# A change to a kernel

A Trainium2 kernel in raw Bass. Each change is traced through the code before it is run; then its result is given, and at the end why.

## The inputs

From the reference program:

~~~python
kernel_name = 'mk_xattn_ffn_d2_seqx_r4_0dbe17'
~~~

The reference program's inputs, by name, type and shape:

~~~text
x: float32 [8, 256, 512]
ctx_2048: float32 [8, 256, 512]
mask_SxS2_bc0: bool [256, 256]
mask_BxS2_bk0: bool [8, 256]
L0_xattn_Wq: float32 [512, 512]
L0_xattn_bq: float32 [512]
L0_xattn_Wk: float32 [128, 512]
L0_xattn_bk: float32 [128]
L0_xattn_Wv: float32 [128, 512]
L0_xattn_bv: float32 [128]
L0_xattn_Wo: float32 [512, 512]
L0_xattn_bo: float32 [512]
L0_ffn_w1: float32 [2048, 512]
L0_ffn_g1: float32 [512]
L0_ffn_w2: float32 [2048, 512]
L0_ffn_g2: float32 [512]
L0_ffn_w3: float32 [512, 2048]
L0_ffn_g3: float32 [2048]
L1_xattn_gamma: float32 []
L1_ffn_w_gate_up: float32 [4096, 512]
L1_ffn_w_down: float32 [512, 2048]
~~~

## The kernel

This version passes the check below. Parts that the changes do not touch are left out, as marked.

~~~python
from contextlib import ExitStack
from itertools import islice
import concourse.bass as bass
from concourse import mybir
ALU = mybir.AluOpType
ACT = mybir.ActivationFunctionType
AX = mybir.AxisListType
F32 = mybir.dt.float32
BF16 = mybir.dt.bfloat16
U8 = mybir.dt.uint8
P = 128
BATCH, SEQ, D = 8, 256, 512
TOKENS = BATCH * SEQ
DC = D // P
ST = SEQ // P
HEADS, GROUPS, HD = 32, 8, 16
SHARE = HEADS // GROUPS
# ... lines 18 to 26 left out
DMA = 16
QJ = 4
# ... lines 29 to 34 left out
def need(engine, semaphore, value):
    if isinstance(value, int) and value <= 0:
        return
    engine.wait_ge(semaphore, value)
# ... lines 39 to 49 left out
def build_masked_attention(nc, io, keep, x_in, x_out):
# ... lines 51 to 59 left out
    MAXES = (0, 0, 2, 2, 3, 3, 3, 3)
    with ExitStack() as ctx:
        sb = lambda name, shape, dt: ctx.enter_context(nc.sbuf_tensor(name, shape, dt))
        ones_row = sb("ones_row", [P, P], BF16)
        xz = sb("a_xz", [P, ST, D], F32)
        xr = sb("a_xr", [P, ST, D], F32)
# ... lines 66 to 73 left out
        c_hi = sb("a_ctx_hi", [P, DC, SEQ], BF16)
        c_lo = sb("a_ctx_lo", [P, DC, SEQ], BF16)
        k_hi = sb("a_k_hi", [P, SEQ], BF16)
        k_lo = sb("a_k_lo", [P, SEQ], BF16)
# ... lines 78 to 98 stand in the diff
        m2 = sb("a_max_split", [P, 2, MU, QJ], BF16)
        m_t = sb("a_max_t", [2 * MU, QJ * P], BF16)
        tern = sb("a_tern_stage", [P, 2, 3, TU], F32)
        part = sb("a_abs_sums", [P, ROUNDS, 3], F32)
        tot = sb("a_abs_total", [P, 3], F32)
# ... lines 104 to 116 stand in the diff
        stage = keep["w123t"][:].rearrange("p j n -> p (j n)").bitcast(F32)[:, 0:W]
        wcol, at = {}, 0
        for name, n in PARTS:
# ... lines 120 to 126 left out
        block = ctx.enter_context(nc.Block())
# ... lines 128 to 136 left out
        def _(sp):
            def inputs(n):
                need(sp, s["zt_done"], n)
                for j in range(QJ):
                    sp.dma_start(place(xz, j), rows(x_in, n, j)).then_inc(s["xz_loaded"], DMA)
                need(sp, s["ctx_split"], 2 * n)
                sp.dma_start(cf[:], io["ctx_t"][:, n * SEQ:(n + 1) * SEQ].rearrange("(c p) t -> p c t", p=P))\
                    .then_inc(s["ctx_loaded"], DMA)
            def stack(n):
# ... lines 146 to 153 left out
                for half in range(2):
# ... lines 155 to 159 left out
                    if half == 0:
                        sp.wait_ge(s["k_out"], (n + 1) * 3 * DMA)
                        sp.dma_start(ks[par][R_HI:R_PAD].rearrange("p j g t -> p j (g t)"),
                                     io["k_scr"].rearrange("a p g t -> (a p) (g t)").rearrange("p (o n) -> p o n", o=1)
                                     .broadcast_to([3 * HD, QJ, GROUPS * SEQ])).then_inc(stacked[par], DMA)
                        sp.dma_start(ks[par][R_PAD:R_PAD + 1].rearrange("p j g t -> p j (g t)"),
                                     io["pad_rows"][n:n + 1, :].rearrange("p (o n) -> p o n", o=1)
                                     .broadcast_to([1, QJ, GROUPS * SEQ])).then_inc(stacked[par], DMA)
# ... lines 168 to 170 left out
            def shift(m):
                sp.wait_ge(s["mt_copied"], m + 1)
                need(sp, s["shift_loaded"], m * DMA)
                sp.dma_start(io["m_scr"], m_t[:]).then_inc(s["mt_out"], DMA)
                sp.wait_ge(s["mt_out"], (m + 1) * DMA)
                sp.dma_start(qs[m % 2][R_SHIFT:R_SHIFT + 2].rearrange("a h t -> a (h t)"),
                             io["m_scr"].rearrange("(a n) t -> a (n t)", a=2)).then_inc(s["shift_loaded"], DMA)
# ... lines 178 to 182 left out
            sp.dma_start(mask_u8, io["mask_qk"].rearrange("(i j) k -> i j k", j=QJ)).then_inc(s["masks_in"], DMA)
            sp.dma_start(stage[:, cols["wq"]].rearrange("p (c n) -> p c n", c=DC),
                         io["wq"].rearrange("(c p) n -> p c n", p=P)).then_inc(s["wq"], DMA)
            sp.dma_start(keep["bq"][:], io["bq"]).then_inc(s["c_loaded"], DMA)
            sp.dma_start(keep["bk"][:], io["bk"].rearrange("(p o) -> p o", o=1)).then_inc(s["c_loaded"], DMA)
            for t in range(ST):
                sp.dma_start(keep["bv"][:, t, :], io["bv"].partition_broadcast(P)).then_inc(s["c_loaded"], DMA)
            sp.dma_start(keep["bo"][:], io["bo"].partition_broadcast(P)).then_inc(s["c_loaded"], DMA)
            inputs(1)
            sp.wait_ge(s["constants"], 4)
            sp.dma_start(io["pad_rows"], pad_bias.rearrange("b g k -> b (g k)")).then_inc(s["pad_out"], DMA)
            sp.wait_ge(s["pad_out"], DMA)
            stack(0)
            sp.dma_start(stage[:, cols["wo"]].rearrange("p (c n) -> p c n", c=DC),
                         io["wo"].rearrange("(c p) n -> p c n", p=P)).then_inc(s["wo"], DMA)
# ... lines 198 to 200 left out
            for b in range(BATCH):
# ... lines 202 to 204 left out
                for j in range(QJ):
                    sp.dma_start(place(xr, j), rows(x_in, b, j)).then_inc(s["xr_loaded"], DMA)
# ... lines 207 to 210 left out
                for j in range(QJ):
                    sp.wait_ge(s["x_updated"], ST * b + j // (QJ // ST) + 1)
                    sp.dma_start(rows(x_out, b, j), place(xr, j)).then_inc(s["stored"], DMA)
            sp.wait_ge(s["stored"], BATCH * QJ * DMA)
        @block.gpsimd
        def _(pool):
            g = nc.gpsimd
            g.memset(keep["ident_bf"][:], 0.0).then_inc(s["ident"], 1)
            g.memset(keep["ident"][:], 0.0).then_inc(s["ident"], 1)
            pool.wait_ge(s["ident"], 2)
            for m in (keep["ident_bf"], keep["ident"]):
                g.affine_select(out=m[:], in_=m[:], compare_op=ALU.not_equal, fill=1.0, base=0,
                                pattern=[[-1, P]], channel_multiplier=1).then_inc(s["ident"], 1)
            g.memset(keep["half"][:], -0.5).then_inc(s["ident"], 1)
            pool.wait_ge(s["ident"], 5)
            def inputs(n):
                pool.wait_ge(s["ctx_loaded"], (n + 1) * DMA)
                need(pool, s["kv_proj"], n)
                g.tensor_copy(c_hi[:], cf[:]).then_inc(s["ctx_split"], 1)
                pool.wait_ge(s["ctx_split"], 2 * n + 1)
                g.tensor_tensor(c_lo[:], cf[:], c_hi[:], ALU.subtract).then_inc(s["ctx_split"], 1)
            def scales(n):
                pool.wait_ge(s["stats_done"], 2 * ST * (n + 1))
                need(pool, s["z_ready"], ST * n)
                g.tensor_scalar(ve[:], mv[:, :, 1], LN_EPS, None, ALU.add).then_inc(s["rstd_done"], 1)
                pool.wait_ge(s["rstd_done"], 2 * n + 1)
                g.tensor_tensor(rstd[:], ve[:], keep["half"][:, 0:ST], ALU.pow).then_inc(s["rstd_done"], 1)
                pool.wait_ge(s["rstd_done"], 2 * n + 2)
# ... lines 239 to 257 stand in the diff
            g.memset(keep["round"][:], ROUND).then_inc(s["ident"], 1)
# ... lines 259 to 278 stand in the diff
                name = ORDER[i]
                act.wait_ge(s[name], DMA)
                act.activation(keep["w_hi"][:, cols[name]], stage[:, cols[name]], ACT.Copy).then_inc(s["w_hi"], 1)
            def normalise(n):
                act.wait_ge(s["shift_done"], ST * (n + 1))
                act.wait_ge(s["xz_loaded"], (n + 1) * QJ * DMA)
                need(act, s["zt_done"], n)
                for t in range(ST):
# ... lines 287 to 316 stand in the diff
                    act.wait_ge(s["kv_proj"], n + 1)
                    need(act, s["k_out"], n * 3 * DMA)
                    act.activation(k_hi[:], X[:, 0, 0:SEQ], ACT.Identity, bias=keep["bk"][:]).then_inc(s["k_hi"], 1)
                if b is not None:
                    out_high(b, DC - 1)
                if n == 0:
                    normalise(1)
# ... lines 324 to 332 left out
            def load_piece(r):
                if r < 2 * ROUNDS:
                    need(act, s["tern_used"], 3 * (r - 1))
                    column = (r % ROUNDS) * TU
                    act.dma_start(tern[:, r % 2], io["w123"].rearrange("p (j n) -> p j n", j=3)[:, :, column:column + TU])\
                        .then_inc(s["tern_loaded"], DMA)
            def third(r, j):
                act.wait_ge(s["tern_loaded"], (r + 1) * DMA)
# ... lines 341 to 348 left out
            def exponentials(b, e):
                g = e // 2
                need(act, s["pv_done"], GROUPS * b + g - 1)
                for jj in range(2):
                    u = 2 * e + jj
                    act.wait_ge(s["score_units"], 4 * GROUPS * b + u + 1)
                    act.activation(pr[:, e % 4, :, jj * P:(jj + 1) * P].rearrange("p r (a i) -> p a r i", a=2),
                                   B[:, u % 2, :].rearrange("p (a r i) -> p a r i", a=2, r=SHARE), ACT.Exp,
                                   scale=HD ** -0.5).then_inc(s["exp_done"], 1)
# ... lines 358 to 366 stand in the diff
                    for k in behind[1:]:
# ... lines 368 to 375 stand in the diff
            split_weight(2)
            load_piece(0)
            project(0, None, None)
# ... lines 379 to 381 left out
            exponentials(0, 0)
            exponentials(0, 1)
            for b in range(BATCH):
                attend(b)
                project(b + 2 if b + 2 < BATCH else None, b + 1 if b + 1 < BATCH else None, b)
# ... lines 387 to 394 left out
        def _(dve):
            v = nc.vector
            def inputs(n):
                dve.wait_ge(s["xz_loaded"], (n + 1) * QJ * DMA)
                need(dve, s["shift_done"], ST * n)
                need(dve, s["z_ready"], ST * n)
                for t in range(ST):
                    v.bn_stats(bn[:, t, :], xz[:, t, :]).then_inc(s["stats_done"], 1)
                for t in range(ST):
                    dve.wait_ge(s["stats_done"], 2 * ST * n + ST + t)
                    v.bn_aggr(mv[:, t, :], bn[:, t, :]).then_inc(s["stats_done"], 1)
            def split_weight(i):
                name = ORDER[i]
# ... lines 408 to 428 stand in the diff
                    for c in range(2):
                        k = 2 * half + c
                        last = v.scalar_tensor_tensor(out=q_lo[:, half, :, c, :],
                                                      in0=X[:, 1 - half, c * SEQ:(c + 1) * SEQ].rearrange("p (j i) -> p j i", j=QJ),
                                                      scalar=keep["bq"][:, k:k + 1], in1=q_hi[:, half, :, c, :],
                                                      op0=ALU.add, op1=ALU.subtract)
# ... lines 435 to 447 stand in the diff
                    dve.wait_ge(s["k_hi"], n + 1)
# ... lines 449 to 465 stand in the diff
                    constants()
                if n is not None:
                    queries_low(n)
                if b is not None:
                    dve.wait_ge(s["bo_added"], ST * (b + 1))
                    for t in range(ST):
                        dve.wait_ge(s["o_proj"], ST * b + t + 1)
                        v.tensor_tensor(xr[:, t, :], X[:, 2 + t, :], xr[:, t, :], ALU.add).then_inc(s["x_updated"], 1)
            def reduce_unit(n, u):
                dve.wait_ge(s["max_units"], MU * n + u + 1)
                v.tensor_reduce(negm[:, u, :], X[:, 2 * (u % 2):2 * (u % 2) + 2, :].rearrange("p a (j k) -> p (a j) k", k=SEQ),
                                AX.X, ALU.max, negate=True).then_inc(s["max_done"], 1)
            def split_max(n):
                dve.wait_ge(s["max_done"], MU * (n + 1))
                v.tensor_scalar(nanm[:], negm[:], -0.1 * MASKED, 3e38, ALU.is_gt, ALU.mult).then_inc(s["m_fix"], 1)
                dve.wait_ge(s["m_fix"], 2 * n + 1)
                v.scalar_tensor_tensor(out=fixm[:], in0=nanm[:], scalar=10.0, in1=negm[:], op0=ALU.mult,
                                       op1=ALU.add).then_inc(s["m_fix"], 1)
                dve.wait_ge(s["m_fix"], 2 * n + 2)
                need(dve, s["mt_done"], n)
                v.tensor_copy(m2[:, 0], fixm[:]).then_inc(s["m_split"], 1)
                dve.wait_ge(s["m_split"], 2 * n + 1)
                v.tensor_tensor(m2[:, 1], fixm[:], m2[:, 0], ALU.subtract).then_inc(s["m_split"], 1)
# ... lines 489 to 505 stand in the diff
                            v.tensor_scalar(keep["w123t"][:, j, (r - ROUNDS) * TU:(r - ROUNDS + 1) * TU], tern[:, r % 2, j, :],
                                            ROUND, ROUND, ALU.add, ALU.subtract).then_inc(s["tern_used"], 1)
                if more:
                    split_max(b + 1)
                if b == TOTAL_AT:
                    dve.wait_ge(s["tern_used"], 3 * ROUNDS)
                    v.tensor_reduce(tot[:], part[:].rearrange("p r j -> p j r"), AX.X, ALU.add).then_inc(s["total"], 1)
                    dve.wait_ge(s["total"], 2)
                    v.tensor_scalar(sc[:, 0, :], TOT, 1.0 / (D * FF), None, ALU.mult).then_inc(s["total"], 1)
# ... lines 515 to 538 left out
            def constants():
                dve.wait_ge(s["constants"], 5)
                v.tensor_copy(ks[0][0:QI], mask_b.rearrange("p j (o k) -> p j o k", o=1)
                              .broadcast_to([QI, QJ, GROUPS, SEQ])).then_inc(s["constants"], 1)
# ... lines 543 to 551 left out
            v.tensor_scalar(pad_bias, pad_u8.rearrange("b (o k) -> b o k", o=1).broadcast_to([BATCH, GROUPS, SEQ]),
                            MASKED, None, ALU.mult).then_inc(s["constants"], 1)
            split_weight(0)
            split_weight(1)
            v.tensor_scalar(mask_b, mask_u8, MASKED, None, ALU.mult).then_inc(s["constants"], 1)
            dve.wait_ge(s["ident"], 3)
            v.tensor_copy(qs[0][0:QI].rearrange("p h (j i) -> p (h j) i", i=QI),
                          keep["ident_bf"][0:QI, 0:QI].rearrange("p (o i) -> p o i", o=1)
                          .broadcast_to([QI, HEADS * QJ, QI])).then_inc(s["constants"], 1)
# ... lines 561 to 566 left out
            for b in range(BATCH):
                attend(b)
                project(b + 2 if b + 2 < BATCH else None, b)
# ... lines 570 to 572 left out
        def _(pe):
            halves = (("w_hi", 0), ("w_hi", 1), ("w_lo", 0))
            def transpose_max(m):
                pe.wait_ge(s["m_split"], 2 * (m + 1))
                for j in range(QJ):
# ... lines 578 to 593 stand in the diff
                    if m is not None:
                        pe.wait_ge(s["max_done"], MU * (m + 1))
                    for t in range(ST):
                        for c in range(DC):
                            dst = X[:, 2 + c // 2, (c % 2) * SEQ + t * P:(c % 2) * SEQ + (t + 1) * P]
# ... lines 599 to 605 stand in the diff
                    pe.wait_ge(s["total"], 1)
                    pe.matmul(TOT, keep["ones"][:], tot[:], start=True, stop=True).then_inc(s["total"], 1)
                    pe.wait_ge(s["total"], 3)
                if n is not None:
# ... lines 610 to 614 left out
                    for k in range(DC):
                        for i, (h, lo) in enumerate(halves):
                            pe.matmul(X[:, 0, 0:SEQ], w[h, "wk"][:, k, :], (c_lo if lo else c_hi)[:, k, :],
                                      start=(k == 0 and i == 0), stop=(k == DC - 1 and i == 2))
                    for t in range(ST):
                        for k in range(DC):
                            for i, (h, lo) in enumerate(halves):
                                last = pe.matmul(X[:, 0, SEQ + t * P:SEQ + (t + 1) * P],
                                                 (c_lo if lo else c_hi)[:, k, t * P:(t + 1) * P], w[h, "wv"][:, k, :],
# ... lines 624 to 630 stand in the diff
                        pe.wait_ge(s["mt_copied"], m + 1)
                    if n == 0:
                        pe.wait_ge(s["w_lo"], 3)
                    for half in range(2):
                        if half:
                            pe.wait_ge(s["v_ready"], n + 1)
# ... lines 637 to 644 left out
                if b is not None:
                    for t in range(ST):
                        if b + 1 < BATCH:
                            first_scores(b + 1, t)
                        if t == 0:
                            pe.wait_ge(s["o_lo"], DC * (b + 1))
                            if b == 0:
                                pe.wait_ge(s["w_lo"], 4)
                            if n is None:
                                pe.wait_ge(s["x_updated"], ST * b)
# ... lines 655 to 659 left out
                        last.then_inc(s["o_proj"], 1)
            def max_unit(n, u):
                par, grp = n % 2, u // 2
                if u == 0:
                    pe.wait_ge(stacked[par], (n // 2 + 1) * 3 * DMA)
                    need(pe, s["x_updated"], ST * (n - 1))
                    if n == 0:
                        pe.wait_ge(s["constants"], 7)
                        pe.wait_ge(s["q_lo"], 4)
                    if n == 1:
                        pe.wait_ge(s["same1"], 2)
                if u >= 2:
                    pe.wait_ge(s["max_done"], MU * n + u - 1)
                for j in range(QJ):
                    last = pe.matmul(X[:, 2 * (u % 2) + j // 2, (j % 2) * SEQ:(j % 2 + 1) * SEQ],
                                     qflat[par][0:K_MAX, 2 * u * SEQ + j * P:2 * u * SEQ + (j + 1) * P],
                                     ks[par][0:K_MAX, j, grp, :], start=True, stop=True)
                last.then_inc(s["max_units"], 1)
            def score_unit(b, e, jj):
                par, grp, kt, u = b % 2, e // 2, e % 2, 2 * e + jj
                queries = qflat[par][0:K_ALL, SHARE * grp * SEQ:SHARE * (grp + 1) * SEQ]\
                    .rearrange("p (c j n) -> p c j n", c=2, j=QJ)
                need(pe, s["exp_done"], 4 * GROUPS * b + u - 1)
                for a in range(2):
                    j = 2 * jj + a
                    last = pe.matmul(B[:, u % 2, a * SEQ:(a + 1) * SEQ], ks[par][0:K_ALL, j, grp, kt * P:(kt + 1) * P],
# ... lines 686 to 705 stand in the diff
                    pe.wait_ge(s["shift_loaded"], (b + 1) * DMA)
                for jj in range(2):
                    score_unit(b, kt, jj)
            def attend(b):
                for g in range(GROUPS):
                    units = list(range(sum(MAXES[:g]), sum(MAXES[:g + 1]))) if b + 1 < BATCH else []
# ... lines 712 to 723 stand in the diff
                    weigh(b, g)
            pe.wait_ge(s["ident"], 5)
            project(0, None, None)
            project(1, None, None)
            for u in range(MU):
                max_unit(0, u)
# ... lines 730 to 732 left out
            for b in range(BATCH):
                attend(b)
                project(b + 2 if b + 2 < BATCH else None, b + 1 if b + 1 < BATCH else None, b)
def build_ternary_ffn(nc, io, keep, x_in, x_out):
# ... lines 737 to 746 left out
    with ExitStack() as ctx:
        sb = lambda name, shape, dt: ctx.enter_context(nc.sbuf_tensor(name, shape, dt))
# ... lines 749 to 782 left out
        s = {n: ctx.enter_context(nc.semaphore("b_" + n)) for n in names}
# ... lines 784 to 791 left out
        def _(sp):
# ... lines 793 to 804 left out
            for t in range(NT):
                sp.wait_ge(s["x_updated"], t + 1)
                sp.dma_start(x_out[t * P:(t + 1) * P, :], xt[:, t % RING, :]).then_inc(s["stored"], DMA)
                if t + RING < NT:
                    sp.wait_ge(s["stored"], (t + 1) * DMA)
                    load(t + RING)
            sp.wait_ge(s["stored"], NT * DMA)
        @block.gpsimd
        def _(pool):
            g = nc.gpsimd
            def x_chain(p):
# ... lines 816 to 833 left out
                spread = [cx[:, k, :].rearrange("p (t o) -> p t o", o=1).broadcast_to([P, 2, 2]) for k in (6, 7)]
# ... lines 835 to 1088 left out
def build_sequence_attention(nc, io, keep, x_in, x_out):
    QT = D // P
    MQ = 4 * QT
    EG = 2 * QT
    RING = 5
    with ExitStack() as ctx:
        sb = lambda name, shape, dt: ctx.enter_context(nc.sbuf_tensor(name, shape, dt))
# ... lines 1096 to 1111 left out
        pr = sb("c_probs", [P, 2, 4, D], F32)
# ... lines 1113 to 1115 left out
        os_sb = sb("c_out_sums", [P, 2, 2, D], F32)
        r16 = sb("c_sums_recip", [P, 16], F32)
        rb = sb("c_recip_rows", [P, D], F32)
# ... lines 1119 to 1121 left out
        OS = ctx.enter_context(nc.psum_tensor("c_psOS", [P, 2, 2, 512], F32))
# ... lines 1123 to 1214 left out
        def _(pool):
# ... lines 1216 to 1220 left out
            def inputs(n):
                need(pool, s["stats_done"], 2 * ST * (n + 1))
                need(pool, s["z_ready"], ST * n)
                g.tensor_scalar(ve[:], mv[:, :, 1], LN_EPS, None, ALU.add).then_inc(s["ve_done"], 1)
                pool.wait_ge(s["ve_done"], 2 * n + 1)
                g.tensor_tensor(rstd[:], ve[:], keep["half"][:, 0:ST], ALU.pow).then_inc(s["ve_done"], 1)
                pool.wait_ge(s["ve_done"], 2 * n + 2)
                for t in range(ST):
                    g.tensor_scalar(nmr[:, t:t + 1], mv[:, t, 0:1], rstd[:, t:t + 1], -1.0, ALU.mult, ALU.mult)\
                        .then_inc(s["rstd_done"], 1)
                pool.wait_ge(s["rstd_done"], ST * (n + 1))
                pool.wait_ge(s["x_loaded"], (n + 1) * DMA)
                need(pool, s["z_lo"], n)
                for t in range(ST):
                    g.tensor_scalar(z[:, t, :], x[:, n % RING, t, :], rstd[:, t:t + 1], nmr[:, t:t + 1], ALU.mult, ALU.add)\
                        .then_inc(s["z_ready"], 1)
# ... lines 1237 to 1248 left out
            def spread(b, quad):
                k = 2 * b + quad
                pool.wait_ge(s["recip_done"], k + 1)
                need(pool, s["recip_turned"], k)
                g.tensor_copy(rb[:].rearrange("p (n r) -> p n r", r=32),
                              r16[:].rearrange("p (n o) -> p n o", o=1).broadcast_to([P, 16, 32]))\
                    .then_inc(s["recip_spread"], 1)
# ... lines 1256 to 1258 left out
                g.tensor_tensor(row, ret[:], row, ALU.add).then_inc(s["x_updated"], 1)
# ... lines 1260 to 1275 left out
        def _(act):
# ... lines 1277 to 1280 left out
            def inputs(n):
                act.wait_ge(s["z_ready"], ST * (n + 1))
                need(act, s["q_out"], n * 2 * DMA)
                act.activation(z_hi[:], z[:], ACT.Copy).then_inc(s["z_hi"], 1)
# ... lines 1285 to 1288 left out
            def exponentials(b, e, shifted=None):
                for j in range(4):
                    if j == 2 and shifted:
                        copy_shift(*shifted)
                    act.wait_ge(s["score_units"], 2 * MQ * b + 4 * e + j + 1)
                    if j == 0:
                        need(act, s["pv_done"], EG * b + e - 1)
                    act.activation(pr[:, e % 2, j, :], B[:, j % 2, :], ACT.Exp, scale=HD1 ** -0.5)\
                        .then_inc(s["exp_done"], 1)
            def results(b, quad):
                act.wait_ge(s["pv_done"], EG * b + QT * (quad + 1))
                need(act, s["ret_done"], 2 * b + quad - 1)
                act.activation(os_sb[:, quad].rearrange("p a n -> p (a n)"), OS[:, quad].rearrange("p a n -> p (a n)"),
                               ACT.Copy).then_inc(s["os_copied"], 1)
# ... lines 1303 to 1328 left out
        def _(dve):
            v = nc.vector
            def inputs(n):
                dve.wait_ge(s["x_loaded"], (n + 1) * DMA)
                need(dve, s["rstd_done"], ST * n)
                for t in range(ST):
                    v.bn_stats(bn[:, t, :], x[:, n % RING, t, :]).then_inc(s["stats_done"], 1)
                for t in range(ST):
                    need(dve, s["stats_done"], ST * 2 * n + ST + t)
                    v.bn_aggr(mv[:, t, :], bn[:, t, :]).then_inc(s["stats_done"], 1)
# ... lines 1339 to 1346 left out
                v.tensor_copy(m2[:, 0, :], negm[:]).then_inc(s["m_split"], 1)
                dve.wait_ge(s["m_split"], 2 * (2 * n + quad) + 1)
                v.tensor_tensor(m2[:, 1, :], negm[:], m2[:, 0, :], ALU.subtract).then_inc(s["m_split"], 1)
            def reciprocals(b, quad):
                k = 2 * b + quad
                dve.wait_ge(s["sums_turned"], k + 1)
                need(dve, s["recip_spread"], k)
                v.reciprocal(r16[:].rearrange("p (a j) -> p a j", a=QT),
                             OS[:, quad, 1, :].rearrange("p (a j r) -> p a j r", a=QT, j=4)[:, :, :, 0])\
                    .then_inc(s["recip_done"], 1)
# ... lines 1357 to 1390 left out
        def _(pe):
# ... lines 1392 to 1404 left out
            def score(b, par, e, j):
# ... lines 1406 to 1408 left out
                head, kt = 4 * (e // QT) + j, e % QT
                pe.matmul(B[:, j % 2, :], ks[par][0:K1 + 2, head, kt * P:(kt + 1) * P], qs[par][0:K1 + 2, head, :],
                          start=True, stop=True).then_inc(s["score_units"], 1)
            def outputs(b, par, e):
                kt = e % QT
# ... lines 1414 to 1420 left out
            def sums(b, e):
                kt = e % QT
# ... lines 1423 to 1428 left out
            def turn_sums(b, quad):
                pe.wait_ge(s["os_copied"], 2 * b + quad + 1)
                for a in range(QT):
                    last = pe.transpose(OS[:, quad, 1, a * P:(a + 1) * P], os_sb[:, quad, 1, a * P:(a + 1) * P], keep["ident"][:])
                last.then_inc(s["sums_turned"], 1)
            def turn_recips(b, quad):
                pe.wait_ge(s["recip_spread"], 2 * b + quad + 1)
                for a in range(QT):
                    last = pe.transpose(OS[:, quad, 1, a * P:(a + 1) * P], rb[:, a * P:(a + 1) * P], keep["ident"][:])
                last.then_inc(s["recip_turned"], 1)
# ... lines 1439 to 1448 left out
            def attend(b, par, n, m):
                pe.wait_ge(s["v_loaded"], (b + 1) * DMA)
                for e in range(EG):
# ... lines 1452 to 1457 left out
                    units = range(max(4 * i - 1, 0), MQ if i == 3 else 4 * i + 3) if n is not None else ()
                    following = (b, par, e + 1) if e + 1 < EG else (n, 1 - par, 0)
                    units = iter(units)
# ... lines 1461 to 1476 left out
def build_gated_ffn(nc, io, keep, x_in, out):
    CT = 4
# ... lines 1479 to 1481 left out
    with ExitStack() as ctx:
        sb = lambda name, shape, dt: ctx.enter_context(nc.sbuf_tensor(name, shape, dt))
        xz = sb("d_xz", [P, CT, D], F32)
        z = sb("d_z", [P, CT, D], F32)
        xr = sb("d_xr", [P, CT, D], F32)
# ... lines 1487 to 1564 left out
        def _(act):
            def transpose(c):
                for k in range(DC):
                    act.wait_ge(s["zt_done"], DC * c + k + 1)
                    act.activation(zt[0][:, k, :], GU[:, k, :], ACT.Copy).then_inc(s["zt_hi"], 1)
# ... lines 1570 to 1573 left out
            def step(c, ahead):
                def high(i):
# ... lines 1576 to 1578 left out
                    act.activation(ht[0][:, i, :], h[:, i % 2, :], ACT.Copy).then_inc(s["h_hi"], 1)
# ... lines 1580 to 1594 left out
        def _(dve):
            v = nc.vector
            def prepare(c):
# ... lines 1598 to 1607 left out
                for t in range(CT):
                    v.tensor_scalar(z[:, t, :], xz[:, t, :], mv[:, t, 0:1], rstd[:, t:t + 1],
                                    ALU.subtract, ALU.mult).then_inc(s["z_ready"], 1)
            def transpose(c):
                for k in range(DC):
                    dve.wait_ge(s["zt_hi"], DC * c + k + 1)
                    v.tensor_tensor(zt[1][:, k, :], GU[:, k, :], zt[0][:, k, :], ALU.subtract).then_inc(s["zt_lo"], 1)
            def step(c, ahead):
                def low(i):
                    dve.wait_ge(s["h_hi"], FC * c + i + 1)
                    v.tensor_tensor(ht[1][:, i, :], h[:, i % 2, :], ht[0][:, i, :], ALU.subtract).then_inc(s["h_lo"], 1)
# ... lines 1619 to 1631 left out
                dve.wait_ge(s["xr_loaded"], (c + 1) * DMA)
                for t in range(CT):
                    dve.wait_ge(s["d_done"], CT * c + t + 1)
                    v.tensor_tensor(xr[:, t, :], DN[:, t, :], xr[:, t, :], ALU.add).then_inc(s["x_updated"], 1)
# ... lines 1636 to 1638 left out
            def transpose(c):
                pe.wait_ge(s["z_ready"], CT * (c + 1))
                need(pe, s["silu_done"], FC * c)
                need(pe, s["h_done"], FC * c)
                for k in range(DC):
                    for t in range(CT):
                        last = pe.transpose(GU[:, k, t * P:(t + 1) * P], z[:, t, k * P:(k + 1) * P], keep["ident"][:])
                    last.then_inc(s["zt_done"], 1)
# ... lines 1647 to 1674 left out
        sb = lambda name, shape, dt: ctx.enter_context(nc.sbuf_tensor(name, shape, dt))
        keep = {
            "ident": sb("ident", [P, P], F32), "ident_bf": sb("ident_bf", [P, P], BF16),
            "ones": sb("ones", [P, P], F32), "half": sb("minus_half", [P, 4], F32),
            "round": sb("round_bias", [P, 1], F32),
            "inv_mean": sb("inv_mean", [P, 3], F32), "level": sb("level", [P, 3], F32),
        }
# ... lines 1682 to 1696 left out
def kernel(**inputs):
    import numpy as np
    import concourse.bacc as bacc
    from concourse.bass_utils import run_bass_kernel_spmd
    def t(a):
        return np.ascontiguousarray(np.asarray(a).T)
    def chunks(a):
# ... lines 1704 to 1711 stand in the diff
        "ctx": np.ascontiguousarray(np.asarray(inputs["ctx_2048"]).reshape(TOKENS, D)),
        "ctx_t": t(np.asarray(inputs["ctx_2048"]).reshape(TOKENS, D)),
# ... lines 1714 to 1720 stand in the diff
        "w_last": np.concatenate([gate_up, chunks(inputs["L1_ffn_w_down"])], axis=1),
        "w123": np.concatenate([chunks(inputs[f"L0_ffn_w{i}"]) for i in (1, 2, 3)], axis=1),
    }
# ... lines 1724 to 1726 left out
    for name, shape, dt in (("pad_rows", (BATCH, GROUPS * SEQ), BF16), ("k_scr", (3, HD, GROUPS, SEQ), BF16),
                            ("q_scr", (3, HD, GROUPS, SHARE * SEQ), BF16), ("m_scr", (4 * GROUPS, 4 * P), BF16),
# ... lines 1729 to 1736 left out
~~~

## The check

Each version is built for the chip and then run in the instruction-level simulator with its race detector on. The run must end, and the outputs must be finite and agree with the reference within bounds. A version can fail by a data race, a semaphore race, a deadlock, NaN or inf, wrong values, a read of memory that it has not written, or a refusal by the build. The simulator fills memory that was never written with NaN and refuses most reads of bytes that still belong to an earlier tile. The race detector takes semaphore waits and drains, with what follows from them, as order. Queue order serves between TensorE's matmuls and transposes, except in the row-tile case below; on another engine it does not order a compute instruction's write after an earlier compute instruction's read, whatever the distance. It also counts as data races, when nothing orders them, two engines on one PSUM bank and 32-partition quadrant, reads included; two matmuls from different row tiles of one tiling mode into one bank and quadrant; and two Pool instructions in which different Q7 cores both read or both write the same 16 partitions, the cores being counted from each operand's start partition. A wait on an engine's compute instruction covers its earlier compute instructions. Most reads of SBUF or PSUM bytes last written under another tensor's name are refused, padding included.

## Change 1, to the kernel above

~~~diff
--- before.py
+++ after.py
@@ -78,21 +78,19 @@
         q_hi = sb("a_q_hi", [P, DC // 2, QJ, 2, QI], BF16)
         q_lo = sb("a_q_lo", [P, DC // 2, QJ, 2, QI], BF16)
         v1 = [sb(f"a_v{i}", [P, ST, GROUPS, 2 * HD], F32) for i in range(2)]
-        one = sb("a_one", [P, 2, 2 * HD], F32)
         qs = [sb(f"a_qs{i}", [P, HEADS, SEQ], BF16) for i in range(2)]
         ks = [sb(f"a_ks{i}", [P, QJ, GROUPS, SEQ], BF16) for i in range(2)]
         pr = sb("a_probs", [P, 4, SHARE, SEQ], F32)
         os_sb = sb("a_out_sums", [P, 2, SEQ], F32)
-        r16 = sb("a_sums_recip", [P, ST, GROUPS], F32)
-        rb = sb("a_recip_rows", [P, ST, P], F32)
-        o_t = sb("a_out_t", [P, DC, SEQ], F32)
+        rq = sb("a_sums_recip", [P, ST, SHARE], F32)
+        o_q = sb("a_out_q", [P, 2, ST, P], F32)
         o_hi = sb("a_out_hi", [P, DC, SEQ], BF16)
         o_lo = sb("a_out_lo", [P, DC, SEQ], BF16)
         spare = pr[:].rearrange("p a r t -> p (a r t)")
         mask_u8 = spare[0:QI, 0:SEQ].bitcast(U8).rearrange("p (j k) -> p j k", j=QJ)
         mask_b = spare[0:QI, SEQ:3 * SEQ].bitcast(BF16).rearrange("p (j k) -> p j k", j=QJ)
         pad_u8 = spare[0:BATCH, 3 * SEQ:3 * SEQ + SEQ // 4].bitcast(U8)
-        pad_bias = o_t[0:BATCH].rearrange("p c t -> p (c t)").bitcast(BF16).rearrange("p (g k) -> p g k", g=GROUPS)
+        pad_bias = spare[0:BATCH, 4 * SEQ:8 * SEQ].bitcast(BF16).rearrange("p (g k) -> p g k", g=GROUPS)
         negm = sb("a_negmax", [P, MU, QJ], F32)
         nanm = sb("a_nanmax", [P, MU, QJ], F32)
         fixm = sb("a_fixmax", [P, MU, QJ], F32)
@@ -104,13 +102,16 @@
         sc = sb("a_scalars", [P, 24, 3], F32)
         X = ctx.enter_context(nc.psum_tensor("a_psX", [P, 4, 512], F32))
         B = ctx.enter_context(nc.psum_tensor("a_psB", [P, 2, 512], F32))
-        OS = ctx.enter_context(nc.psum_tensor("a_psOS", [P, 2, 2, SEQ], F32))
+        OS = ctx.enter_context(nc.psum_tensor("a_psOS", [P, 512], F32))
+        TB = ctx.enter_context(nc.psum_tensor("a_psTB", [P, 2, SEQ], F32))
+        TURNED, BACK = TB[:, 0, :], TB[:, 1, :]
+        by_query = TURNED.rearrange("p (t r d) -> p t r d", t=ST, r=SHARE)
         TOT = X[:, 0, 0:3]
         names = ("wq wk wv wo c_loaded masks_in pad_out ident constants same1 w_hi w_lo "
                  "xz_loaded ctx_loaded xr_loaded stats_done rstd_done shift_done z_ready ctx_split kv_proj "
                  "k_hi k_lo v_ready zt_done zt_hi zt_lo q_proj q_hi q_lo k_out q_out stacked0 stacked1 max_units max_done "
-                 "m_fix m_split mt_done mt_copied mt_out shift_loaded score_units exp_done pv_done os_copied sums_turned "
-                 "recip_done recip_spread recip_turned o_norm o_hi o_lo o_proj x_updated bo_added stored tern_loaded "
+                 "m_fix m_split mt_done mt_copied mt_out shift_loaded score_units exp_done pv_done os_copied turned "
+                 "recip_done o_norm turned_back o_hi o_lo o_proj x_updated bo_added stored tern_loaded "
                  "tern_used tanh_done total scalar_chain").split()
         s = {n: ctx.enter_context(nc.semaphore("a_" + n)) for n in names}
         stacked = [s["stacked0"], s["stacked1"]]
@@ -239,19 +240,10 @@
                 for t in range(ST):
                     g.tensor_scalar(nmr[:, t:t + 1], mv[:, t, 0:1], rstd[:, t:t + 1], -1.0, ALU.mult, ALU.mult)\
                         .then_inc(s["shift_done"], 1)
-            def spread(b, c):
-                k = DC * b + c
-                pool.wait_ge(s["recip_done"], k + 1)
-                need(pool, s["recip_turned"], k)
-                g.tensor_copy(rb[:].rearrange("p t (n d) -> p (t n) d", d=HD),
-                              r16[:].rearrange("p t (n o) -> p (t n) o", o=1).broadcast_to([P, ST * GROUPS, HD]))\
-                    .then_inc(s["recip_spread"], 1)
             scales(0)
             inputs(0)
             for i in range(2):
-                g.memset(v1[i][:], 0.0).then_inc(s["ident"], 1)
-                g.memset(one[:, i, i * HD:(i + 1) * HD], 1.0).then_inc(s["ident"], 1)
-                g.memset(one[:, i, (1 - i) * HD:(2 - i) * HD], 0.0).then_inc(s["ident"], 1)
+                g.memset(v1[i][:], 1.0).then_inc(s["ident"], 1)
             scales(1)
             inputs(1)
             g.memset(keep["ones"][:], 1.0).then_inc(s["ident"], 1)
@@ -259,20 +251,16 @@
             pool.wait_ge(s["constants"], 7)
             g.tensor_copy(ks[1][0:QI], ks[0][0:QI]).then_inc(s["same1"], 1)
             g.tensor_copy(qs[1][0:QI], qs[0][0:QI]).then_inc(s["same1"], 1)
-            pool.wait_ge(s["ident"], 13)
+            pool.wait_ge(s["ident"], 9)
             pool.wait_ge(s["same1"], 2)
             for b in range(BATCH):
-                for c in range(DC):
-                    spread(b, c)
-                    if c == 0 and b + 2 < BATCH:
-                        scales(b + 2)
-                    if c == 1 and b + 2 < BATCH:
-                        inputs(b + 2)
-                    if c == 2:
-                        pool.wait_ge(s["c_loaded"], 5 * DMA)
-                        pool.wait_ge(s["xr_loaded"], (b + 1) * QJ * DMA)
-                        for t in range(ST):
-                            g.tensor_tensor(xr[:, t, :], xr[:, t, :], keep["bo"][:], ALU.add).then_inc(s["bo_added"], 1)
+                if b + 2 < BATCH:
+                    scales(b + 2)
+                    inputs(b + 2)
+                pool.wait_ge(s["c_loaded"], 5 * DMA)
+                pool.wait_ge(s["xr_loaded"], (b + 1) * QJ * DMA)
+                for t in range(ST):
+                    g.tensor_tensor(xr[:, t, :], xr[:, t, :], keep["bo"][:], ALU.add).then_inc(s["bo_added"], 1)
         @block.scalar
         def _(act):
             def split_weight(i):
@@ -287,30 +275,28 @@
                     act.activation(xz[:, t, :], xz[:, t, :], ACT.Identity, scale=rstd[:, t:t + 1], bias=nmr[:, t:t + 1])\
                         .then_inc(s["z_ready"], 1)
             def out_high(b, c):
-                act.wait_ge(s["o_norm"], DC * b + c + 1)
+                act.wait_ge(s["turned_back"], DC * b + c + 1)
                 if c == 0:
                     need(act, s["o_proj"], ST * b)
-                act.activation(o_hi[:, c, :], o_t[:, c, :], ACT.Copy).then_inc(s["o_hi"], 1)
-            def results(b, c):
-                act.wait_ge(s["pv_done"], GROUPS * b + 2 * c + 2)
-                need(act, s["o_norm"], DC * b + c)
-                act.activation(os_sb[:].rearrange("p a t -> p (a t)"), OS[:, c % 2].rearrange("p a t -> p (a t)"), ACT.Copy)\
-                    .then_inc(s["os_copied"], 1)
+                act.activation(o_hi[:, c, :], BACK, ACT.Copy).then_inc(s["o_hi"], 1)
+            def results(b, g):
+                k = GROUPS * b + g
+                act.wait_ge(s["pv_done"], k + 1)
+                need(act, s["turned"], k - 1)
+                act.activation(os_sb[:, g % 2, :], OS[:, 0:SEQ], ACT.Copy).then_inc(s["os_copied"], 1)
             def copy_max(m):
                 act.wait_ge(s["mt_done"], m + 1)
                 need(act, s["mt_out"], m * DMA)
                 act.activation(m_t[:], X[0:2 * MU, 1, :].bitcast(BF16)[:, 0:QJ * P], ACT.Copy).then_inc(s["mt_copied"], 1)
             def project(n, m, b):
                 if b is not None:
-                    results(b, DC - 1)
+                    results(b, GROUPS - 1)
                 if n is not None:
                     act.wait_ge(s["zt_done"], n + 1)
                     act.activation(zt_hi[:], X[:, 2:4, :].rearrange("p a (c t) -> p (a c) t", t=SEQ), ACT.Copy)\
                         .then_inc(s["zt_hi"], 1)
                 if m is not None:
                     copy_max(m)
-                if b is not None:
-                    out_high(b, DC - 2)
                 if n is not None:
                     if n == 0:
                         act.wait_ge(s["c_loaded"], 5 * DMA)
@@ -358,9 +344,10 @@
             def attend(b):
                 for g in range(1, GROUPS):
                     behind = thirds(b, g)
+                    exponentials(b, 2 * g)
+                    results(b, g - 1)
                     if g in (3, 5, 7):
-                        results(b, (g - 3) // 2)
-                    exponentials(b, 2 * g)
+                        out_high(b, (g - 3) // 2)
                     for k in behind[:1]:
                         third(*k)
                     exponentials(b, 2 * g + 1)
@@ -368,8 +355,6 @@
                         third(*k)
                     if g == 6 and b + 2 < BATCH:
                         normalise(b + 2)
-                    if g in (5, 7):
-                        out_high(b, (g - 5) // 2)
             split_weight(0)
             split_weight(1)
             normalise(0)
@@ -408,21 +393,22 @@
                 dve.wait_ge(s["w_hi"], i + 1)
                 v.tensor_tensor(keep["w_lo"][:, cols[name]], stage[:, cols[name]], keep["w_hi"][:, cols[name]],
                                 ALU.subtract).then_inc(s["w_lo"], 1)
-            def reciprocals(b, c):
-                k = DC * b + c
-                dve.wait_ge(s["sums_turned"], k + 1)
-                need(dve, s["recip_spread"], k)
-                v.reciprocal(r16[:], OS[:, c % 2, 1, :].rearrange("p (t n d) -> p t n d", t=ST, n=GROUPS)[:, :, :, 0])\
-                    .then_inc(s["recip_done"], 1)
-            def normalise(b, c):
-                need(dve, s["o_lo"], DC * (b - 1) + c + 1)
-                dve.wait_ge(s["recip_turned"], DC * b + c + 1)
-                v.tensor_tensor(o_t[:, c, :], OS[:, c % 2, 1, :], os_sb[:, 0, :], ALU.mult).then_inc(s["o_norm"], 1)
+            def normalise(b, g):
+                k, c = GROUPS * b + g, g // 2
+                dve.wait_ge(s["turned"], k + 1)
+                v.reciprocal(rq[:], by_query[:, :, :, HD]).then_inc(s["recip_done"], 1)
+                if g % 2 == 0:
+                    need(dve, s["turned_back"], DC * b + c - 1)
+                dve.wait_ge(s["recip_done"], k + 1)
+                v.tensor_tensor(o_q[:, c % 2, :, (g % 2) * P // 2:(g % 2 + 1) * P // 2].rearrange("p t (r d) -> p t r d", d=HD),
+                                by_query[:, :, :, 0:HD],
+                                rq[:].rearrange("p t (r o) -> p t r o", o=1).broadcast_to([P, ST, SHARE, HD]),
+                                ALU.mult).then_inc(s["o_norm"], 1)
             def out_low(b, c):
                 dve.wait_ge(s["o_hi"], DC * b + c + 1)
                 if c == 0:
                     need(dve, s["o_proj"], ST * b)
-                v.tensor_tensor(o_lo[:, c, :], o_t[:, c, :], o_hi[:, c, :], ALU.subtract).then_inc(s["o_lo"], 1)
+                v.tensor_tensor(o_lo[:, c, :], BACK, o_hi[:, c, :], ALU.subtract).then_inc(s["o_lo"], 1)
             def queries_low(n):
                 for half in range(2):
                     dve.wait_ge(s["q_hi"], 2 * n + half + 1)
@@ -435,13 +421,11 @@
                     last.then_inc(s["q_lo"], 1)
             def project(n, b):
                 if b is not None:
-                    reciprocals(b, DC - 1)
+                    normalise(b, GROUPS - 1)
                 if n is not None:
                     dve.wait_ge(s["zt_hi"], n + 1)
                     v.tensor_tensor(zt_lo[:], X[:, 2:4, :].rearrange("p a (c t) -> p (a c) t", t=SEQ), zt_hi[:],
                                     ALU.subtract).then_inc(s["zt_lo"], 1)
-                if b is not None:
-                    out_low(b, DC - 2)
                 if n == 0:
                     split_weight(2)
                 if n is not None:
@@ -449,17 +433,12 @@
                     v.scalar_tensor_tensor(out=k_lo[:], in0=X[:, 0, 0:SEQ], scalar=keep["bk"][:], in1=k_hi[:],
                                            op0=ALU.add, op1=ALU.subtract).then_inc(s["k_lo"], 1)
                     if n < 2:
-                        dve.wait_ge(s["ident"], 11)
+                        dve.wait_ge(s["ident"], 7)
                         dve.wait_ge(s["c_loaded"], 5 * DMA)
-                    for odd in range(2):
-                        for t in range(ST):
-                            last = v.tensor_tensor(
-                                v1[n % 2][:, t, odd::2, odd * HD:(odd + 1) * HD],
-                                X[:, 0, SEQ + t * P:SEQ + (t + 1) * P].rearrange("p (g d) -> p g d", d=HD)[:, odd::2],
-                                keep["bv"][:, t].rearrange("p (g d) -> p g d", d=HD)[:, odd::2], ALU.add)
-                    last.then_inc(s["v_ready"], 1)
+                    v.tensor_tensor(v1[n % 2][:, :, :, 0:HD],
+                                    X[:, 0, SEQ:2 * SEQ].rearrange("p (t g d) -> p t g d", t=ST, d=HD),
+                                    keep["bv"][:].rearrange("p t (g d) -> p t g d", d=HD), ALU.add).then_inc(s["v_ready"], 1)
                 if b is not None:
-                    normalise(b, DC - 1)
                     out_low(b, DC - 1)
                 if n == 0:
                     inputs(1)
@@ -489,17 +468,17 @@
             def attend(b):
                 more = b + 1 < BATCH
                 for g in range(GROUPS):
-                    if more:
-                        for u in range(sum(MAXES[:g]), sum(MAXES[:g + 1])):
-                            reduce_unit(b + 1, u)
-                    if g in (2, 4, 6):
-                        reciprocals(b, g // 2 - 1)
+                    units = list(range(sum(MAXES[:g]), sum(MAXES[:g + 1]))) if more else []
+                    for u in units[:1]:
+                        reduce_unit(b + 1, u)
                     if g in (3, 5, 7):
-                        normalise(b, (g - 3) // 2)
+                        out_low(b, (g - 3) // 2)
+                    for u in units[1:]:
+                        reduce_unit(b + 1, u)
+                    if g >= 1:
+                        normalise(b, g - 1)
                     if g == 3 and b + 2 < BATCH:
                         inputs(b + 2)
-                    if g in (5, 7):
-                        out_low(b, (g - 5) // 2)
                     for r, j in thirds(b, g):
                         if r >= ROUNDS:
                             dve.wait_ge(s["tanh_done"], 3 * (r - ROUNDS) + j + 1)
@@ -578,16 +557,19 @@
                     last = pe.transpose(X[0:2 * MU, 1, :].bitcast(BF16)[:, j * P:(j + 1) * P],
                                         m2[:].rearrange("p a u j -> p (a u) j")[:, :, j], keep["ident_bf"][:])
                 last.then_inc(s["mt_done"], 1)
-            def turn_sums(b, c):
-                pe.wait_ge(s["os_copied"], DC * b + c + 1)
+            def turn(b, g):
+                k = GROUPS * b + g
+                pe.wait_ge(s["os_copied"], k + 1)
+                need(pe, s["o_norm"], k)
+                need(pe, s["o_lo"], DC * b + max(g // 2 - 1, 0) + (g == GROUPS - 1))
                 for t in range(ST):
-                    last = pe.transpose(OS[:, c % 2, 1, t * P:(t + 1) * P], os_sb[:, 1, t * P:(t + 1) * P], keep["ident"][:])
-                last.then_inc(s["sums_turned"], 1)
-            def turn_recips(b, c):
-                pe.wait_ge(s["recip_spread"], DC * b + c + 1)
+                    last = pe.transpose(TURNED[:, t * P:(t + 1) * P], os_sb[:, g % 2, t * P:(t + 1) * P], keep["ident"][:])
+                last.then_inc(s["turned"], 1)
+            def turn_back(b, c):
+                pe.wait_ge(s["o_norm"], GROUPS * b + 2 * c + min(3, GROUPS - 2 * c))
                 for t in range(ST):
-                    last = pe.transpose(OS[:, c % 2, 1, t * P:(t + 1) * P], rb[:, t, :], keep["ident"][:])
-                last.then_inc(s["recip_turned"], 1)
+                    last = pe.transpose(BACK[:, t * P:(t + 1) * P], o_q[:, c % 2, t, :], keep["ident"][:])
+                last.then_inc(s["turned_back"], 1)
             def project(n, m, b):
                 if n is not None:
                     pe.wait_ge(s["z_ready"], ST * (n + 1))
@@ -599,7 +581,7 @@
                             last = pe.transpose(dst, xz[:, t, c * P:(c + 1) * P], keep["ident"][:])
                     last.then_inc(s["zt_done"], 1)
                 if b is not None:
-                    turn_sums(b, DC - 1)
+                    turn(b, GROUPS - 1)
                 if m is not None:
                     transpose_max(m)
                 if b == TOTAL_AT:
@@ -624,7 +606,7 @@
                                                  start=(k == 0 and i == 0), stop=(k == DC - 1 and i == 2))
                     last.then_inc(s["kv_proj"], 1)
                 if b is not None:
-                    turn_recips(b, DC - 1)
+                    turn_back(b, DC - 1)
                 if n is not None:
                     pe.wait_ge(s["zt_lo"], n + 1)
                     if m is not None:
@@ -686,20 +668,13 @@
                                      queries[:, :, j, :], start=True, stop=True)
                 last.then_inc(s["score_units"], 1)
             def weigh(b, grp):
-                par, c = b % 2, grp // 2
-                if grp % 2 == 0:
-                    need(pe, s["o_norm"], DC * b + c - 1)
-                pe.wait_ge(s["exp_done"], 4 * (GROUPS * b + grp + 1))
+                par, k = b % 2, GROUPS * b + grp
+                need(pe, s["os_copied"], k)
+                pe.wait_ge(s["exp_done"], 4 * (k + 1))
                 for kt in range(2):
                     for r in range(SHARE):
-                        pe.matmul(OS[32 * r:32 * r + 32, c % 2, 0, :], v1[par][:, kt, grp, :],
-                                  pr[:, (2 * grp + kt) % 4, r, :], start=(grp % 2 == 0 and kt == 0),
-                                  stop=(grp % 2 == 1 and kt == 1), skip_group_check=True)
-                for kt in range(2):
-                    for r in range(SHARE):
-                        last = pe.matmul(OS[32 * r:32 * r + 32, c % 2, 1, :], one[:, grp % 2, :],
-                                         pr[:, (2 * grp + kt) % 4, r, :], start=False,
-                                         stop=(grp % 2 == 1 and kt == 1), skip_group_check=True)
+                        last = pe.matmul(OS[32 * r:32 * r + 32, 0:SEQ], v1[par][:, kt, grp, :],
+                                         pr[:, (2 * grp + kt) % 4, r, :], start=(kt == 0), stop=(kt == 1))
                 last.then_inc(s["pv_done"], 1)
             def first_scores(b, kt):
                 if kt == 0:
@@ -712,12 +687,14 @@
                     if g + 1 < GROUPS:
                         score_unit(b, 2 * g + 2, 0)
                         score_unit(b, 2 * g + 2, 1)
-                    for u in units:
+                    for u in units[:1]:
                         max_unit(b + 1, u)
-                    if g in (2, 4, 6):
-                        turn_sums(b, g // 2 - 1)
                     if g in (3, 5, 7):
-                        turn_recips(b, (g - 3) // 2)
+                        turn_back(b, (g - 3) // 2)
+                    for u in units[1:]:
+                        max_unit(b + 1, u)
+                    if g >= 1:
+                        turn(b, g - 1)
                     if g + 1 < GROUPS:
                         score_unit(b, 2 * g + 3, 0)
                         score_unit(b, 2 * g + 3, 1)
@@ -1704,8 +1681,6 @@
         a = np.asarray(a).T
         return np.ascontiguousarray(a.reshape(-1, P, a.shape[1]).transpose(1, 0, 2)).reshape(P, -1)
     by_share = np.arange(D).reshape(GROUPS, SHARE, HD).transpose(1, 0, 2).reshape(-1)
-    wo = t(inputs["L0_xattn_Wo"]).reshape(GROUPS // 2, 2, SHARE, HD, D).transpose(0, 2, 1, 3, 4)
-    wo = np.ascontiguousarray(wo).reshape(D, D)
     gate_up = chunks(inputs["L1_ffn_w_gate_up"]).reshape(P, DC, 2, FC, P).transpose(0, 3, 2, 1, 4).reshape(P, -1)
     arrays = {
         "x": np.ascontiguousarray(np.asarray(inputs["x"]).reshape(TOKENS, D)),
@@ -1714,7 +1689,7 @@
         "mask_qk": np.ascontiguousarray(np.asarray(inputs["mask_SxS2_bc0"])),
         "mask_pad": np.ascontiguousarray(np.asarray(inputs["mask_BxS2_bk0"])),
         "wq": np.ascontiguousarray(t(inputs["L0_xattn_Wq"])[:, by_share]), "wk": t(inputs["L0_xattn_Wk"]), "wv": t(inputs["L0_xattn_Wv"]),
-        "wo": wo, "bq": t(np.asarray(inputs["L0_xattn_bq"])[by_share].reshape(DC, P)), "bk": np.asarray(inputs["L0_xattn_bk"]),
+        "wo": t(inputs["L0_xattn_Wo"]), "bq": t(np.asarray(inputs["L0_xattn_bq"])[by_share].reshape(DC, P)), "bk": np.asarray(inputs["L0_xattn_bk"]),
         "bv": np.asarray(inputs["L0_xattn_bv"]), "bo": np.asarray(inputs["L0_xattn_bo"]),
         "g1": np.asarray(inputs["L0_ffn_g1"]), "g2": np.asarray(inputs["L0_ffn_g2"]), "g3": np.asarray(inputs["L0_ffn_g3"]),
         "gamma": np.asarray(inputs["L1_xattn_gamma"]).reshape(1),
~~~

### Trace

1. The diff, hunk by hunk.
 - Hunk 1 drops `one`, `r16`, `rb`, `o_t`. It adds `rq` and `o_q` and moves `pad_bias` into `spare`.
 - Hunk 2 makes `OS` one bank. It adds `TB`, one bank holding `TURNED` and `BACK`, and replaces `sums_turned`, `recip_spread` and `recip_turned` by `turned` and `turned_back`.
 - Hunk 3 removes Pool `spread` and makes `v1` all ones with 2 memsets instead of 6.
 - Hunk 4 changes the Pool wait `ident` 13 to 9 and makes the Pool loop straight.
 - Hunk 5: ACT `out_high` reads `BACK`; `results` runs per group into `os_sb[:, g % 2]`.
 - Hunks 6 and 7 reorder ACT `attend`.
 - Hunk 8: DVE `normalise(b, g)` reads `TURNED` and writes `rq` and `o_q`; `out_low` reads `BACK`.
 - Hunks 9 and 10 change DVE `project`: `ident` wait 11 to 7, and one `v1` write.
 - Hunk 11 reorders DVE `attend`.
 - Hunk 12: PE `turn` and `turn_back` replace `turn_sums` and `turn_recips`.
 - Hunks 13 and 14 change PE `project`.
 - Hunk 15: `weigh` keeps only the V matmuls.
 - Hunk 16 reorders PE `attend`.
 - Hunks 17 and 18 put `wo` in natural row order.

2. Space and layout. PSUM: X 4 banks, B 2, OS 512 fp32 = 1, TB 2 x 256 fp32 = 1, total 8. In SBUF, `r16`, `rb`, `o_t` and `one` go (64 + 1024 + 4096 + 256 bytes), while `rq` (32) and `o_q` (2048) arrive, so it shrinks. `spare` has 4096 fp32; `pad_bias` takes 1024 to 2047, which is 2048 bf16 = 8 x 256. `pad_u8` ends at 832 and `mask_b` at 768, so none overlap.

3. Can `exponentials(0, 1)`, which writes `pr[:, 1]` (fp32 1024 to 2047), overtake the DMA that reads `pad_bias`? SP waits `pad_out` before `stack(0)`, whose completion feeds `stacked[0]`. PE waits for that in `max_unit(0, 0)`, and the score units that ACT waits on come after it. The chain orders them.

4. `ident` counts. Pool reaches 5 after `half`, 7 after two `v1` memsets, 8 after `ones`, 9 after `round`. DVE waits 7 before the first `v1` writes and Pool waits 9. Both agree with the new counts.

5. `weigh`, b=0, grp=0. Column group r writes partitions 32r to 32r+31, columns 0 to 255, with `start` at kt=0. The Trainium skill's PSUM page makes the cleared region bank x quadrant, so the four r groups do not disturb each other. Columns 0 to 15 of each 32 carry V, and 16 to 31 the ones, giving the sum. `need(pe, s["os_copied"], k)` protects OS from the next group.

6. `results(b, g)`: at k=2, `turned >= 1` frees `os_sb[:, 0]`, last read by turn 0. The buffer index matches.

7. `normalise(b, g)`: `by_query[:, :, :, HD]` is the sum column. The product takes one PSUM operand and the SBUF broadcast. `rq` is rewritten only after `turned >= k+1`, and that turn waited `o_norm >= k`, so the earlier product is finished. `o_q[:, c % 2]` is reused at c=2 after `turned_back >= DC*b + 1`, covering c=0. The column index (g%2)*64 + 16r + d with chunk g//2 is feature 64g + 16r + d, which natural-order `wo` expects.

8. `turn_back(b, c)` waits `o_norm >= GROUPS * b + 2 * c + min(3, GROUPS - 2 * c)`. For b=0: c=0 gives 3, c=1 gives 5, c=2 gives 7, c=3 gives 8. Only `normalise` increments `o_norm` in the printed lines, once per group. Chunk 0 itself needs just groups 0 and 1, so 3 asks for `normalise(0, 2)`. Is that one reachable by then?

9. PE `attend(0)` by hand.
 - g=0: scores, no units, no turn, then `weigh(0, 0)`.
 - g=1: `turn(0, 0)` waits `os_copied >= 1`; then `weigh(0, 1)`.
 - g=2: `turn(0, 1)` waits `os_copied >= 2` and `o_norm >= 1`; then `weigh(0, 2)`.
 - g=3: two score units, the first of `units`, then `turn_back(0, 0)`, waiting `o_norm >= 3`. `turn(0, 2)` stands after it: `if g >= 1: turn(b, g - 1)` follows `for u in units[1:]`.
 So `turned` is 2 when PE stops at this wait.

10. DVE `attend(0)`. g=1 runs `normalise(0, 0)` and g=2 runs `normalise(0, 1)`, so `o_norm` = 2. At g=3 it does the first `reduce_unit`, then `out_low(0, 0)`, waiting `o_hi >= 1`. `normalise(0, 2)` comes later in that iteration and itself waits `turned >= 3`.

11. ACT at g=3 runs `exponentials(0, 6)`, `results(0, 2)`, then `out_high(0, 0)`, waiting `turned_back >= 1`. Hence PE waits for `o_norm` 3; that needs `turned` 3, which is behind PE's own wait. A second ring runs `turned_back` to `o_hi` to `out_low` to `normalise(0, 2)` and back to `o_norm`. Could batch 0 be spared by `need`? No: `turn_back` uses a plain `pe.wait_ge` with 3, and no earlier batch has raised `o_norm`. MAXES only decides `units`, which never touch it. Batch 0 stops for ever.

12. Anything earlier on the way? Before g=3 of batch 0, only turns 0 and 1 write TB. Turn 1 waits `o_norm >= 1`, so PE never meets DVE in that bank, and nobody has read `BACK`. OS is handed between PE and ACT by `pv_done` and `os_copied`. The merged `v1` write waits `kv_proj` through `k_hi`, and the memsets by `ident` 7. No earlier fault shows.

13. A further suspicion, were PE to get past: `turn(0, 2)` asks `o_lo >= 0`, hence nothing, while ACT or DVE could be reading `BACK` in the same bank after `turn_back(0, 0)`. That would be a bank conflict between engines. It lies behind the blocked wait and cannot be reached.

14. Pool without `spread`: `scales(2)` waits `stats_done` for batch 2, which DVE issues at g=3 after `normalise(0, 2)`. Pool therefore also stands still, as a consequence.

15. Ranking: the circular wait at `turn_back(0, 0)` is certain on every schedule and met first. The bank conflict on TB lies behind it. The run is expected to stop in batch 0, group 3, with PE, ACT, DVE and Pool all waiting.

Verdict before the run: it deadlocks (chance of passing: 3 in 100).

### Result

The version deadlocked.

~~~text
DeadlockException: Deadlock detected!
simulate(): machine quiescent with 41 timeline(s) still parked — deadlock:
  core 0 I-136: parked on SemWait { wait: SyncWait { sync_type: semaphore, id: 139, ant_name: Some("a_mt_copied"), wait_mode: sem_ge_imm, wait_value: Some(2), wait_reg: None }, receive_overhead_ns: 0 }
  core 0 I-2026: parked on SemWait { wait: SyncWait { sync_type: semaphore, id: 134, ant_name: Some("a_max_units"), wait_mode: sem_ge_imm, wait_value: Some(19), wait_reg: None }, receive_overhead_ns: 7 }
  core 0 I-3342: parked on SemWait { wait: SyncWait { sync_type: semaphore, id: 143, ant_name: Some("a_exp_done"), wait_mode: sem_ge_imm, wait_value: Some(15), wait_reg: None }, receive_overhead_ns: 29 }
[cut]
~~~

## Trying a fix

I-3342 waits for `a_exp_done` 15: `score_unit(0, 8, 0)` on PE, u = 16, at g=3. ACT reaches 14 with `exponentials(0, 6)`; the 15th is in `exponentials(0, 7)`, behind the new `out_high(0, 0)`, which waits for `turned_back` 1. PE issues `turn_back(0, 0)` after that score. I-2026, `a_max_units` 19, is `reduce_unit(1, 2)`; I-136, `a_mt_copied` 2, is `shift(1)`; both only follow. `out_high` must stand after the second exponentials. Behind lie step 11's ring (`o_norm` 3) and step 13's bank conflict. Chunk c needs 2c + 2 products, and those are all the turns issued by then; `turn(b, g)` must wait for `g // 2` low halves of the batch, since `turn_back` precedes `turn`. Counts fit the printed order on PE and DVE.

~~~diff
--- before.py
+++ after.py
@@ -347,9 +347,9 @@
                     exponentials(b, 2 * g)
                     results(b, g - 1)
-                    if g in (3, 5, 7):
-                        out_high(b, (g - 3) // 2)
                     for k in behind[:1]:
                         third(*k)
                     exponentials(b, 2 * g + 1)
+                    if g in (3, 5, 7):
+                        out_high(b, (g - 3) // 2)
                     for k in behind[1:]:
                         third(*k)
@@ -562,10 +562,10 @@
                 pe.wait_ge(s["os_copied"], k + 1)
                 need(pe, s["o_norm"], k)
-                need(pe, s["o_lo"], DC * b + max(g // 2 - 1, 0) + (g == GROUPS - 1))
+                need(pe, s["o_lo"], DC * b + g // 2)
                 for t in range(ST):
                     last = pe.transpose(TURNED[:, t * P:(t + 1) * P], os_sb[:, g % 2, t * P:(t + 1) * P], keep["ident"][:])
                 last.then_inc(s["turned"], 1)
             def turn_back(b, c):
-                pe.wait_ge(s["o_norm"], GROUPS * b + 2 * c + min(3, GROUPS - 2 * c))
+                pe.wait_ge(s["o_norm"], GROUPS * b + 2 * c + 2)
                 for t in range(ST):
                     last = pe.transpose(BACK[:, t * P:(t + 1) * P], o_q[:, c % 2, t, :], keep["ident"][:])
~~~

At g=3 ACT now raises `exp_done` to 16 before it waits for `turned_back`; PE finds `o_norm` 2 and turns chunk 0 back; ACT and DVE read `BACK`; then `turn(0, 2)` passes on `o_lo` 1. The same order holds at g=5 and 7 and in `project`, so TB has one engine at a time. The risk is a left-out line, such as one behind `third`, that ties ACT to DVE, or a later fault never reached so far. Space is unchanged. Chance of passing: 84 in 100.

The patched version passed the check.

The pass bears out the three edits together: the order cure, the count 2c + 2 and the `o_lo` wait. None was tested alone, so neither step 11's ring nor step 13's conflict is shown by a run, and the patched version was not run on a chip. It cures the fault and keeps the change. It gives up the early place of `out_high`: it now follows the second exponentials and whatever `third` call `behind[:1]` holds. No other printed place needs mending.

## Why change 1 failed

The code decides: each engine takes its waits in program order, so a wait must not stand before what its own signal needs. Before the change, ACT waited between the exponentials only for results already on their way, and `out_high` stood at the end of the iteration. A chip would hang too; the Trainium skill's hang page lists unsatisfiable semaphore waits as a cause.

The trace in hindsight. The outcome was foreseen from a wrong first cause: the cycle of steps 8 to 11 is in the code, but it lies behind another one.

Step 9, "when PE stops at this wait", is false: PE stops earlier, in `score_unit(0, 8, 0)`, with `turn_back(0, 0)` still to come. Step 10 has DVE do the first `reduce_unit`, "then `out_low(0, 0)`"; DVE parks in that `reduce_unit`. Step 11 lists ACT's order correctly, but its "Hence PE waits for `o_norm` 3" is false of this run. Step 12, "No earlier fault shows", misses the cycle through the exponentials. Step 15, "met first", falls with it.

Step 13's doubt holds in the code: `turn(0, 2)` asks `o_lo` 0. The patched version asks `g // 2` = 1, so it lacks this fault. The race itself was not run.

To carry over. When a change adds or moves a wait for another engine's signal, list the waits which that engine meets before it gives the signal, and check that none of them needs, directly or through a further engine, a signal that stands behind the new wait. Here that means working out the `exp_done` value that PE needs before `turn_back`, and checking that ACT reaches it before `out_high`.
